# A change to a kernel

A Trainium2 kernel in raw Bass. Each change is traced through the code before it is run; then its result is given, and at the end why.

## The inputs

From the reference program:

~~~python
kernel_name = 'mk_gnn_resnorm_d4_gnn_r8_f1b6bf'
~~~

The reference program's inputs, by name, type and shape:

~~~text
x: float32 [6250, 128]
src: int32 [100000]
dst: int32 [100000]
edge_attr_128: float32 [100000, 128]
L0_gnn_w1: float32 [128, 128]
L0_gnn_b1: float32 [128]
L0_gnn_we: float32 [128, 128]
L0_gnn_be: float32 [128]
L0_gnn_eps: float32 []
L0_gnn_gn_weight: float32 [128]
L0_gnn_gn_bias: float32 [128]
L0_gnn_gn_mean_scale: float32 [128]
L1_gnn_W_w: float32 [128, 128]
L1_gnn_W_b: float32 [128]
L1_gnn_a_w: float32 [256, 1]
L1_gnn_a_b: float32 [1]
L2_gnn_Wq: float32 [128, 128]
L2_gnn_bq: float32 [128]
L2_gnn_Wk: float32 [128, 128]
L2_gnn_bk: float32 [128]
L2_gnn_Wv: float32 [128, 128]
L2_gnn_bv: float32 [128]
L3_gnn_re_w1: float32 [384, 256]
L3_gnn_re_b1: float32 [256]
L3_gnn_re_w2: float32 [256, 128]
L3_gnn_re_b2: float32 [128]
L3_gnn_oe_w1: float32 [128, 256]
L3_gnn_oe_b1: float32 [256]
L3_gnn_oe_w2: float32 [256, 128]
L3_gnn_oe_b2: float32 [128]
L3_gnn_ea_w1: float32 [256, 256]
L3_gnn_ea_b1: float32 [256]
L3_gnn_ea_w2: float32 [256, 128]
L3_gnn_ea_b2: float32 [128]
~~~

## The kernel

This version passes the check below. Parts that the changes do not touch are left out, as marked.

~~~python
from contextlib import ExitStack
import numpy as np
import concourse.bass as bass
from concourse import mybir
from concourse.alu_op_type import AluOpType as ALU
F32 = mybir.dt.float32
BF16 = mybir.dt.bfloat16
I32 = mybir.dt.int32
ACT = mybir.ActivationFunctionType
AX = mybir.AxisListType
P = 128
N, E, D = 6250, 100000, 128
HID = 256
HEADS, HD = 8, 16
NT = 50
NP = NT * P
RT = (N + P - 1) // P
ET = (E + P - 1) // P
EP = ET * P
PAD_NODE = RT * P - 1
G = 4
GROUPS = 4
U = G * GROUPS
ITERS = 2 * -(-(ET + RT - 1) // (2 * U))
RING = 64
TILE_GROUPS = -(-ET // G)
CYCLES = -(-ET // U)
TILE_COLS = (CYCLES + 1) * U
# ... lines 29 to 34 stand in the diff
def semaphores(nc, c, prefix):
    taken = []
    def take(name):
        taken.append(nc.alloc_semaphore(prefix + name))
        return taken[-1]
    def give_back():
        nc.clear_and_free_semaphores(taken)
# ... lines 42 to 62 left out
def staggered(eng, per, *stages, loads=0):
    rounds = (min(lag + count for _, lag, count in stages) - loads) // per
    def fixed(turns):
        for t in turns:
            for stage, lag, count in stages:
                if 0 <= t - lag < count:
                    stage(*divmod(t - lag, per))
    fixed(range(loads))
    with eng.Fori(0, rounds) as m:
        for t in range(loads, loads + per):
            for stage, lag, _ in stages:
                stage(m + (t - lag) // per, (t - lag) % per)
    fixed(range(loads + rounds * per, max(lag + count for _, lag, count in stages)))
def load_steps(nc, eng, row, first, top, count=U):
    _, vals = nc.values_load_multi_w_load_instructions(
        row[0:1, bass.ds(first, count)], engines=[eng.engine], min_val=0, max_val=top,
        skip_runtime_bounds_check_because="the step table is clamped to this range when it is made")
    return vals
def phase_tables(nc, k, table0, table, agg):
    with ExitStack() as c:
# ... lines 83 to 100 left out
        base = sb("t_base", [P, SB], F32)
# ... lines 102 to 121 left out
        with nc.Block() as block:
            @block.sync
            def _(sp):
# ... lines 125 to 127 left out
                first = [(k.w["L0_gnn_w1t"][:], k.small["L0_gnn_w1t"]),
# ... lines 129 to 180 left out
                def link(ins):
                    n[0] += 1
                    ins.then_inc(chain, 1)
                    v.wait_ge(chain, n[0])
# ... lines 185 to 281 left out
            def _(pe):
                pe.wait_ge(rows, 1)
                for n in range(2):
                    for b, (first, past) in enumerate(((0, 512), (512, ET))):
                        mm = pe.matmul(k.psum[:, 2 * n + b, 0:past - first], k.ones[0:1, :], pair[0:1, n, first:past],
                                       start=True, stop=True)
                mm.then_inc(spread, 1)
                def multiply(g):
# ... lines 290 to 293 left out
                    for q in range(n):
                        mm = pe.matmul(k.psum[:, 6 + g % 2, q * D:(q + 1) * D], tile_t[:, g % 2, q, :],
# ... lines 296 to 298 left out
                for g, (at, n) in enumerate(quads):
                    if g >= 2:
                        pe.wait_ge(x_copied, g - 1)
                    for q in range(n):
                        mm = pe.transpose(k.psum[:, 4 + g % 2, q * P:(q + 1) * P], k.X[:, at + q, :], k.ident[:])
# ... lines 304 to 318 left out
def phase_linear(nc, k, name, X, W, cols, bias, OUT, tables=(), also=None, scale=1.0, parts=None, extra=(),
                 storing=None, after=None):
    with ExitStack() as c:
# ... lines 322 to 325 left out
        staged, turned, copied, product, added, stored = (
# ... lines 327 to 336 left out
        with nc.Block() as block:
            @block.vector
            def _(v):
# ... lines 340 to 342 left out
                def add(i, j):
# ... lines 344 to 346 left out
                    for b, to in kinds:
                        for at in range(0, SIZES[j], fit):
# ... lines 349 to 352 left out
                            if scale == 1.0:
                                ins = v.tensor_tensor(to_n, of_n, b_n, ALU.add)
                            else:
                                ins = v.scalar_tensor_tensor(out=to_n, in0=of_n, scalar=scale, in1=b_n, op0=ALU.mult, op1=ALU.add)
# ... lines 357 to 368 left out
            def _(pe):
                pe.sem_inc(product, NG)
                def turn(i, j):
# ... lines 372 to 374 left out
                    for q in range(SIZES[j]):
                        mm = pe.transpose(k.psum[:, j, q * P:(q + 1) * P], tile[:, j, q, :], k.ident[:])
                    mm.then_inc(turned, 1)
                def multiply(i, j):
# ... lines 379 to 381 left out
                    for q in range(SIZES[j]):
                        mm = pe.matmul(k.psum[:, banks[j] + q // fit, (q % fit) * cols:(q % fit + 1) * cols],
# ... lines 384 to 387 left out
            def _(a):
# ... lines 389 to 395 left out
                def make(part):
                    def make_part(i, j):
                        if part == 0:
                            a.wait_ge(added, len(kinds) * (NG * i + j + 1 + NG))
                        else:
                            a.wait_ge(reduced[part - 1], NG * i + j + 1)
                        nc.scalar.copy(parts[:, tiles(i, j), part, :], OUT[:, tiles(i, j), :]).then_inc(parted[part], 1)
# ... lines 403 to 408 left out
            def _(sp):
                for to, of in extra:
                    sp.dma_start(to, of).then_inc(stored, 16)
                if tables:
                    def store(i, j):
                        sp.wait_ge(added, len(kinds) * (NG * i + j + 1 + NG))
# ... lines 415 to 421 left out
def vector_chain(sem, v):
    n = [0]
    def link(ins):
        n[0] += 1
        ins.then_inc(sem, 1)
        v.wait_ge(sem, n[0])
    return link
class Norm:
# ... lines 430 to 438 left out
    def vector(self, link, v, Y, OUT):
        of_cut = lambda cut: (b[:, cut] for b in (self.mean, self.half, self.root, self.shift))
        for n, cut in enumerate(self.CUTS):
            for t in range(cut.start, cut.stop):
                ins = v.bn_stats(self.stats[:, t, :], Y[:, t, :])
            ins.then_inc(self.counted, 1)
# ... lines 445 to 450 left out
            v.tensor_scalar(mean, mean, 0.5, None, ALU.mult)
            v.tensor_scalar(root, root, 1.0 / D, EPS, ALU.mult, ALU.add)
            link(v.scalar_tensor_tensor(out=half, in0=half, scalar=0.25, in1=half, op0=ALU.mult, op1=ALU.mult))
            v.tensor_tensor(root, root, half, ALU.add).then_inc(self.ask, 1)
        for n, cut in enumerate(self.CUTS):
# ... lines 456 to 458 left out
            v.scalar_tensor_tensor(out=shift, in0=mean, scalar=-1.0, in1=root, op0=ALU.mult, op1=ALU.mult).then_inc(self.known, 1)
            for t in range(cut.start, cut.start + self.ON_VECTOR):
                ins = v.tensor_scalar(OUT[:, t, :], Y[:, t, :], self.mean[:, t:t + 1], self.root[:, t:t + 1],
                                      ALU.subtract, ALU.mult)
            ins.then_inc(self.done, 1)
    def scalar(self, a, Y, OUT):
# ... lines 465 to 467 left out
        for n, cut in enumerate(self.CUTS):
            a.wait_ge(self.known, n + 1)
            for t in range(cut.start + self.ON_VECTOR, cut.stop):
                ins = self.nc.scalar.activation(OUT[:, t, :], Y[:, t, :], ACT.Identity, bias=self.shift[:, t:t + 1],
                                                scale=self.root[:, t:t + 1])
            ins.then_inc(self.scaled, 1)
def phase_conv_edges(nc, k, table, agg, room, by_src):
    with ExitStack() as c:
# ... lines 476 to 478 left out
        ring = room[:, 0:RING * D].rearrange("p (u d) -> p u d", d=D)
        rows = room[:, RING * D:(RING + U) * D].rearrange("p (u d) -> p u d", d=D)
        ea = room[:, (RING + U) * D:(RING + 2 * U) * D].rearrange("p (j e) -> p j e", e=G * P)
        oh = sb("oh", [P, 2, G, P], F32)
        ea_in = [sem(f"ea_in{j}") for j in range(GROUPS)]
        row_in = k.row_in
        ea_free, row_free, idx_ready, pool_turn = sem("ea_free"), sem("row_free"), sem("idx_ready"), sem("pool_turn")
        product, summed, msg_ready, oh_ready, spread, added = (
# ... lines 487 to 493 stand in the diff
        of_ring = lambda j: ring[:, G * j:G * j + G, :]
        with nc.Block() as block:
            @block.sync
            def _(sp):
                def load(i, j):
                    sp.wait_ge(ea_free, PER * i + j + 1)
                    sp.dma_start(ea[:, j % GROUPS, :], k.ea_t[:, bass.ds((PER * i + j) * (G * P), G * P)]
                                 ).then_inc(ea_in[j % GROUPS], 16)
                staggered(sp, PER, (load, 0, TILE_GROUPS))
            @block.gpsimd
            def _(g):
                def gather(i, j):
                    if j % GROUPS == 0:
                        g.wait_ge(idx_ready, TURNS * i + j // GROUPS + 1)
                    g.wait_ge(row_free, PER * i + j + 1)
                    g.sem_inc(pool_turn, 1)
                    for q in range(G):
                        u = G * (j % GROUPS) + q
                        g.indirect_dma_start(out=rows[:, u, :], out_offset=None, in_=table,
                                             in_offset=bass.IndirectOffsetOnAxis(ap=idx[:, j // GROUPS % 2, u:u + 1], axis=0)
                                             ).then_inc(row_in[u], 16)
                staggered(g, PER, (gather, 0, TILE_GROUPS))
            @block.tensor
            def _(pe):
                pe.sem_inc(ea_free, GROUPS)
                pe.sem_inc(spread, 2)
                regs = {}
                def edge_product(i, j):
                    n = PER * i + j
                    pe.wait_ge(summed, n + 1)
                    pe.wait_ge(ea_in[j % GROUPS], 16 * (TURNS * i + j // GROUPS) + 16)
                    for q in range(G):
                        mm = pe.matmul(k.psum[:, j % 2, q * D:(q + 1) * D], ea[:, j % GROUPS, q * P:(q + 1) * P],
                                       k.w["L0_gnn_wet"][:], start=True, stop=True)
                    mm.then_inc(product, 1)
                    pe.wait_ge(product, n + 1)
                    pe.sem_inc(ea_free, 1)
                def sum_into_nodes(i, j):
                    n = PER * i + j
                    if j % GROUPS == 0:
                        regs["slot"] = load_steps(nc, pe, k.slot, n * G, RING - 1)
                    pe.wait_ge(msg_ready, min(n + 1, TILE_GROUPS) if isinstance(n, int) else n + 1)
                    pe.wait_ge(oh_ready, n + 1)
                    pe.wait_ge(added, G * n + G)
                    for q in range(G):
                        mm = pe.matmul(k.psum[:, 2 + j % 2, q * D:(q + 1) * D], oh[:, j % 2, q, :],
                                       ring[:, bass.ds(regs["slot"][G * (j % GROUPS) + q], 1), :], start=True, stop=True)
                    mm.then_inc(spread, 1)
                staggered(pe, PER, (edge_product, 0, TILE_GROUPS), (sum_into_nodes, 1, STEP_GROUPS), loads=1)
            @block.scalar
            def _(a):
                def act(i, j):
                    a.wait_ge(summed, PER * i + j + 3)
                    nc.scalar.activation(of_ring(j), of_ring(j), ACT.Silu).then_inc(msg_ready, 1)
# ... lines 548 to 555 stand in the diff
                v.sem_inc(row_free, GROUPS)
                v.sem_inc(added, 2 * G)
                for n in range(2):
                    v.tensor_copy(idx[:, n, :], k.tile_idx[:, n * U:(n + 1) * U]).then_inc(idx_ready, 1)
                rel, hi, live = k.rel_cols[:], k.hi_cols, oh[:].rearrange("p a q d -> p (a q d)")[:, 0:ST]
                v.tensor_scalar(live, rel, 0.0, None, ALU.is_ge).then_inc(marked, 1)
                v.wait_ge(marked, 1)
                v.scalar_tensor_tensor(out=live, in0=rel, scalar=float(P), in1=live, op0=ALU.is_lt, op1=ALU.mult).then_inc(marked, 1)
                v.wait_ge(marked, 2)
                v.scalar_tensor_tensor(out=hi, in0=hi, scalar=1.0, in1=live, op0=ALU.add, op1=ALU.mult).then_inc(marked, 1)
# ... lines 566 to 568 left out
                def match_high(i, j):
                    if j % GROUPS == 0:
                        v.tensor_scalar(same_high[:], k.hi_rows[:], k.lane[:, bass.ds(TURNS * i + j // GROUPS, 1)], None,
                                        ALU.is_equal).then_inc(matched, 1)
                def count_high(i, j):
                    if j % GROUPS == 2:
                        n = TURNS * i + j // GROUPS
                        v.wait_ge(matched, n + 1)
                        v.tensor_reduce(k.count[:, :, bass.ds(n, 1)], same_high[:], AX.X, ALU.add).then_inc(counted, 1)
                def one_hot(i, j):
                    n = PER * i + j
                    v.wait_ge(spread, n + 1)
                    v.tensor_tensor(oh[:, j % 2], k.lane[:].unsqueeze(1).to_broadcast([P, G, P]),
                                    k.rel_cols[:, bass.ds(n * G, G)].unsqueeze(2).to_broadcast([P, G, P]),
                                    ALU.is_equal).then_inc(oh_ready, 1)
                def message(i, j):
                    n = PER * i + j
                    v.wait_ge(product, n + 1)
                    for q in range(G):
                        v.wait_ge(row_in[G * (j % GROUPS) + q], 16 * (TURNS * i + j // GROUPS) + 16)
# ... lines 589 to 593 left out
                def next_idx(i, j):
                    n = TURNS * i + j // GROUPS + 2
                    if j % GROUPS == GROUPS - 1 and not (isinstance(n, int) and n >= CYCLES):
                        v.tensor_copy(idx[:, j // GROUPS % 2, :], k.tile_idx[:, bass.ds(n * U, U)]).then_inc(idx_ready, 1)
                regs = {}
                def add_sums(i, j):
                    n = PER * i + j
                    if j % GROUPS == 0:
                        regs["node"] = load_steps(nc, v, k.ek[1], n * G, RT - 1)
                    v.wait_ge(spread, n + 3)
                    for q in range(G):
                        t = regs["node"][G * (j % GROUPS) + q]
                        v.wait_ge(added, G * n + q + 2 * G)
                        v.tensor_tensor(agg[:, bass.ds(t, 1), :], agg[:, bass.ds(t, 1), :],
                                        k.psum[:, 2 + j % 2:3 + j % 2, q * D:(q + 1) * D], ALU.add).then_inc(added, 1)
# ... lines 609 to 611 left out
def phase_conv_nodes(nc, k, Y, S1):
    with ExitStack() as c:
# ... lines 614 to 616 left out
        total = sb("total", [P, 2, D], F32)
# ... lines 618 to 622 left out
        with nc.Block() as block:
# ... lines 624 to 666 left out
            def _(g):
                g.wait_ge(x_used, 1)
                g.tensor_tensor(k.X[:], k.X[:], k.b["L0_gnn_gn_bias"][:].unsqueeze(1).to_broadcast(wide), ALU.add).then_inc(x_biased, 1)
            @block.tensor
            def _(pe):
                for n in range(2):
                    pe.wait_ge(want, n + 1)
                    pe.matmul(k.psum[:, n, 0:D], k.ones[:], total[:, n, :], start=True, stop=True).then_inc(have, 1)
def phase_scores_nodes(nc, k, Hs, S, S2):
    with ExitStack() as c:
# ... lines 677 to 681 left out
        def _(g):
            g.tensor_tensor(S2, Hs, a_w[1], ALU.mult).then_inc(multiplied, 1)
        @block.vector
        def _(v):
            link = vector_chain(chain, v)
            link(v.tensor_tensor(S, Hs, a_w[0], ALU.mult))
# ... lines 688 to 690 left out
def phase_order(nc, k, room):
    with ExitStack() as c:
# ... lines 693 to 700 left out
        count16 = c.enter_context(nc.sbuf_tensor("o_count16", [P, SB, NT], BF16))
        digit = c.enter_context(nc.sbuf_tensor("o_digit", [P, 3, SB * NT], BF16))
        base, base_i, part_i = take([P, SB, NT]), take([P, SB * NT], I32), take([P, 3, SB * NT], I32)
        total, tiles_f, upto, first, junk = (take([P, NT]) for _ in range(5))
        tiles_i = take([P, NT], I32)
        node, nought = take([P, SB]), take([P, NT])
# ... lines 707 to 709 left out
        with nc.Block() as block:
            @block.tensor
            def _(pe):
# ... lines 713 to 718 left out
                for j in range(SB):
                    mm = pe.matmul(of(SB), k.ones16[:], count16[:, j, :], start=(j == 0), stop=(j == SB - 1))
                mm.then_inc(summed, 1)
            @block.vector
            def _(v):
                link = vector_chain(chain, v)
# ... lines 725 to 737 stand in the diff
                link(v.tensor_scalar(part_i[:, 0, :], base_i, 12, None, ALU.arith_shift_right))
                link(v.tensor_scalar(part_i[:, 1, :], base_i, 6, 63, ALU.arith_shift_right, ALU.bitwise_and))
                link(v.tensor_scalar(part_i[:, 2, :], base_i, 63, None, ALU.bitwise_and))
                v.tensor_copy(digit[:], part_i).then_inc(digits_known, 1)
                for j in range(SB):
                    link(v.tensor_scalar(junk[:, 0:RT], upto[:, 0:RT], k.step_no[:, j:j + 1], 0.0, ALU.is_le, ALU.add,
                                         accum_out=node[:, j:j + 1]))
                v.tensor_copy(table, node).then_inc(table_known, 1)
            @block.sync
            def _(sp):
# ... lines 748 to 755 left out
                sp.dma_start(k.order[0:1, :], k.order_dram[0:1, :]).then_inc(got, 16)
                sp.wait_ge(got, 16)
                sp.wait_ge(stored, 48)
def phase_permute(nc, k, H, scores, by_src, room, room16):
    G8 = 8
    PER = U // G8
    WIDE = NT + 1
    with ExitStack() as c:
# ... lines 764 to 778 left out
        spill = room[:, U * ROW + 2 * ST:U * ROW + 2 * ST + P]
        slot_of = room[:, U * ROW + 2 * ST + P:U * ROW + 2 * ST + 2 * P].bitcast(I32)
        part = c.enter_context(nc.sbuf_tensor("p_part", [P, 4, U], F32))
# ... lines 782 to 792 left out
        with nc.Block() as block:
            @block.sync
            def _(sp):
                sp.dma_start(k.soft[:, 0:1], k.small["L1_gnn_a_b"].to_broadcast([P, 1])).then_inc(bias_in, 16)
                with sp.Fori(0, ITERS) as i:
                    for j in range(PER):
# ... lines 799 to 802 left out
                        sp.dma_start(rel[:, j, :], rel_flat[:, at].to_broadcast([P, G8 * P])).then_inc(rel_in[j], 16)
                        sp.wait_ge(lo_used, PER * i + j + 1)
                        sp.sem_inc(sp_turn, 1)
                        sp.dma_start(lo[:, j, :], lo_flat[:, at].to_broadcast([P, G8 * P])).then_inc(lo_in[j], 16)
# ... lines 807 to 810 left out
            def _(pe):
                pe.sem_inc(placed_done, PER)
                regs = {}
# ... lines 814 to 816 left out
                        regs["node"] = load_steps(nc, pe, k.ek[1], i * U, RT - 1)
# ... lines 818 to 823 left out
                def score(i, j):
# ... lines 825 to 828 left out
                    for q in range(G8):
                        cols = k.psum[:, j, q * WIDE:(q + 1) * WIDE]
                        pe.matmul(cols[:, 0:NT], is_lo[:, j, q * P:(q + 1) * P], k.src_score[:], start=True, stop=True)
                        mm = pe.matmul(cols[:, NT:WIDE], is_rel[:, j, q * P:(q + 1) * P],
                                       k.dst_score[:, bass.ds(regs["node"][G8 * j + q], 1), :], start=True, stop=True)
                    mm.then_inc(scored, 1)
                def expand(i, j):
                    n = PER * i + j
                    for h in range(2):
                        pe.wait_ge(rows_ready, 2 * n + h + 1)
                        for q in range(G * h, G * h + G):
                            mm = pe.matmul(k.psum[:, 4 + 2 * j + h, (q % G) * D:(q % G + 1) * D],
                                           is_rel[:, j, q * P:(q + 1) * P], H[:, bass.ds(regs["node"][G8 * j + q], 1), :],
                                           start=True, stop=True)
                        mm.then_inc(expanded, 1)
# ... lines 844 to 868 left out
            def _(v):
                link_no = [0]
                def link(ins):
                    link_no[0] += 1
                    ins.then_inc(preset, 1)
                    v.wait_ge(preset, link_no[0])
                v.sem_inc(rel_used, PER)
                v.sem_inc(lo_used, PER)
                v.sem_inc(scored, PER)
                v.sem_inc(read, PER)
                v.sem_inc(place_read, PER)
                v.memset(mask[:, :, :, NT:WIDE], 1.0)
# ... lines 881 to 887 stand in the diff
                link(v.scalar_tensor_tensor(out=pen, in0=k.src_cols[:], scalar=float(N), in1=far, op0=ALU.is_ge, op1=ALU.add))
                link(v.tensor_scalar(pen, pen, 0.0, NEG, ALU.is_gt, ALU.mult))
                v.wait_ge(bias_in, 16)
                def matrices(i, j):
                    v.wait_ge(rel_in[j], 16 * i + 16)
                    v.wait_ge(rows_ready, 2 * (PER * i + j) + 2)
                    v.tensor_scalar(is_rel[:, j, :], rel[:, j, :], k.part[:, 0:1], None, ALU.is_equal).then_inc(rel_used, 1)
                def make_mask(i, j):
                    n = PER * i + j
                    v.wait_ge(placed_done, n + 1)
                    v.tensor_tensor(mask[:, j, :, 0:NT], k.lane[:, 0:NT].unsqueeze(1).to_broadcast([P, G8, NT]),
                                    k.hi_cols[:, eight(i, j)].unsqueeze(2).to_broadcast([P, G8, NT]),
                                    ALU.is_equal).then_inc(mask_ready, 1)
                def pick_place(i, j):
                    n = PER * i + j
                    v.wait_ge(placed_done, n + 1 + PER)
                    v.tensor_tensor(placed[:, j], k.psum[:, 2 + j, 0:G8 * NT].rearrange("p (q n) -> p q n", q=G8),
                                    mask[:, j, :, 0:NT], ALU.mult).then_inc(place_read, 1)
                def pick_score(i, j):
                    n = PER * i + j
                    v.wait_ge(scored, n + 1 + PER)
                    v.tensor_tensor(picked[:, j].rearrange("p q n -> p (q n)"), k.psum[:, j, 0:G8 * WIDE],
                                    mask[:, j].rearrange("p q n -> p (q n)"), ALU.mult).then_inc(read, 1)
                def sum_place(i, j):
                    v.wait_ge(place_read, PER * i + j + 1 + PER)
                    v.tensor_reduce(part[:, 0, G8 * j:G8 * j + G8], placed[:, j], AX.X, ALU.add).then_inc(chain, 1)
                def sum_score(i, j):
                    v.wait_ge(read, PER * i + j + 1 + PER)
                    v.tensor_reduce(part[:, 1, G8 * j:G8 * j + G8], picked[:, j], AX.X, ALU.add).then_inc(chain, 1)
                def bias(i, j):
                    v.wait_ge(chain, 4 * (PER * i + j) + 2)
                    v.tensor_scalar(part[:, 2, G8 * j:G8 * j + G8], part[:, 1, G8 * j:G8 * j + G8], k.soft[:, 0:1], None,
                                    ALU.add).then_inc(chain, 1)
                def source(i, j):
                    v.wait_ge(slot_free, PER * i + j + 1)
                    v.scalar_tensor_tensor(out=rows[:, G8 * j:G8 * j + G8, D + 1], in0=k.hi_cols[:, eight(i, j)], scalar=-float(P),
                                           in1=k.src_cols[:, eight(i, j)], op0=ALU.mult, op1=ALU.add)
                def leak(i, j):
                    at = slice(G8 * j, G8 * j + G8)
                    v.wait_ge(chain, 4 * (PER * i + j) + 3)
                    v.scalar_tensor_tensor(out=part[:, 3, at], in0=part[:, 2, at], scalar=0.01, in1=part[:, 2, at],
                                           op0=ALU.mult, op1=ALU.max).then_inc(chain, 1)
                def where(i, j):
                    v.tensor_tensor(idx[:, G8 * j:G8 * j + G8], part[:, 0, G8 * j:G8 * j + G8], far[:, eight(i, j)], ALU.add)
                def penalty(i, j):
# ... lines 933 to 935 left out
                    v.tensor_tensor(rows[:, at, D], part[:, 3, at], pen[:, eight(i, j)], ALU.add).then_inc(ready, 1)
# ... lines 937 to 940 left out
            def _(g):
                with g.Fori(0, ITERS) as i:
                    for u in range(U):
# ... lines 944 to 949 left out
                        g.indirect_dma_start(out=by_src, out_offset=bass.IndirectOffsetOnAxis(ap=idx[:, u:u + 1], axis=0),
# ... lines 951 to 953 left out
def phase_softmax(nc, k, scores):
    with ExitStack() as c:
# ... lines 956 to 958 left out
        e = scores[:, 0:STEPS]
        with nc.Block() as block:
            @block.vector
            def _(v):
# ... lines 963 to 969 left out
                link(v.tensor_scalar(m[:, 3:4], k.psum[:, 1, 0:1], -1.0, None, ALU.mult))
# ... lines 971 to 977 left out
            @block.tensor
            def _(pe):
                pe.wait_ge(ask, 1)
                pe.matmul(k.psum[0:1, 0, 0:P], m[:, 1:2], k.ident[:], start=True, stop=True).then_inc(told, 1)
                pe.wait_ge(ask, 2)
                pe.matmul(k.psum[:, 1, 0:1], k.ones[0:1, :], m[0:1, 2:3], start=True, stop=True).then_inc(told, 1)
# ... lines 984 to 1000 stand in the diff
                with sp.Fori(0, TURNS) as i:
                    for g in range(SLOTS):
                        sp.wait_ge(product, SLOTS * i + g + 1)
                        sp.dma_start(ring[:, g * G:(g + 1) * G, :], tiled[:, bass.ds((SLOTS * i + g) * G, G), :]
                                     ).then_inc(group_in[g], 16)
            @block.scalar
            def _(a):
                def weigh(i, g):
                    a.wait_ge(group_in[g], 16 * i + 16)
                    nc.scalar.activation(weight[:, g, :], ring[:, g * G:(g + 1) * G, D], ACT.Exp,
# ... lines 1011 to 1017 stand in the diff
                pipeline(a, TURNS, SLOTS, weigh, scale)
            @block.tensor
            def _(pe):
                pe.sem_inc(product, SLOTS)
                with pe.Fori(0, TURNS) as i:
                    for g in range(SLOTS):
# ... lines 1024 to 1058 stand in the diff
        norm = Norm(nc, c, sem, "b_")
        chain = sem("chain")
        with nc.Block() as block:
            @block.vector
            def _(v):
                link = vector_chain(chain, v)
                link(v.scalar_tensor_tensor(out=Y, in0=agg, scalar=k.soft[:, 5:6], in1=k.X[:], op0=ALU.mult, op1=ALU.add))
# ... lines 1066 to 1069 left out
def phase_heads_edges(nc, k, table, Q3, agg, AW, room, before):
    with ExitStack() as c:
# ... lines 1072 to 1077 left out
        oh = sb("oh", [P, 2, G, P], F32)
# ... lines 1079 to 1085 left out
        oht_ready, oh_ready, product, kq_ready, clipped, weighed, msg_ready, spread, added, zero, chain = (
            sem(n) for n in ("oht_ready", "oh_ready", "product", "kq_ready", "clipped", "weighed", "msg_ready", "spread",
                             "added", "zero", "chain"))
        rel_flat = k.rel_rows.rearrange("(o s) e -> o (s e)", o=1)
        sums = lambda j, q: k.psum[:, 2 + 2 * (j % 2) + q // 2, (q % 2) * AW:(q % 2 + 1) * AW]
        with nc.Block() as block:
            @block.sync
            def _(sp):
                with sp.Fori(0, ITERS) as i:
                    for j in range(GROUPS):
# ... lines 1096 to 1098 left out
                        sp.dma_start(rel[:, j, :], rel_flat[:, at].to_broadcast([P, G * P])).then_inc(rel_in[j], 16)
# ... lines 1100 to 1111 left out
            def _(pe):
                regs = {}
                def expand(i, j):
                    if j == 0:
                        regs["node"] = load_steps(nc, pe, k.ek[1], i * U, RT - 1)
# ... lines 1117 to 1119 left out
                    for q in range(G):
                        for part in range(3):
                            mm = pe.matmul(k.psum[:, j % 2, q * D:(q + 1) * D], oht[:, j % 2, q * P:(q + 1) * P],
                                           Q3[:, bass.ds(regs["node"][G * j + q], 1), part, :],
                                           start=(part == 0), stop=(part == 2))
                    mm.then_inc(product, 1)
                def sum_into_nodes(i, j):
                    n = GROUPS * i + j
                    pe.wait_ge(msg_ready, n + 1 + GROUPS)
                    pe.wait_ge(oh_ready, n + 1)
                    pe.wait_ge(added, G * n + G)
                    for q in range(G):
                        mm = pe.matmul(sums(j, q), oh[:, j % 2, q, :], msg[:, j % 2, q, :], start=True, stop=True)
                    mm.then_inc(spread, 1)
                pipeline(pe, ITERS, GROUPS, expand, sum_into_nodes, lags=(0, 2))
            @block.scalar
            def _(a):
                with a.Fori(0, ITERS) as i:
                    for j in range(GROUPS):
# ... lines 1139 to 1141 left out
                        nc.scalar.activation(msg[:, j % 2, :, D:D + HEADS], score[:, j % 2], ACT.Exp).then_inc(weighed, 1)
            @block.vector
            def _(v):
                v.memset(agg, 0.0).then_inc(zero, 1)
# ... lines 1146 to 1151 left out
                v.sem_inc(added, 2 * G)
                def stage(i, j):
                    v.tensor_copy(idx[:, G * j:G * j + G], k.src_cols[:, bass.ds(i * U + G * j, G)]).then_inc(idx_ready, 1)
                for j in range(GROUPS):
                    stage(0, j)
                def expand_matrix(i, j):
                    v.wait_ge(rel_in[j], 16 * i + 16)
                    v.tensor_scalar(oht[:, j % 2, :], rel[:, j, :], k.part[:, 0:1], None, ALU.is_equal).then_inc(oht_ready, 1)
# ... lines 1160 to 1185 left out
                regs = {}
# ... lines 1187 to 1189 left out
                            regs["node"] = load_steps(nc, v, k.ek[1], i * U, RT - 1)
# ... lines 1191 to 1220 left out
def phase_relation_edges(nc, k, table, D3, agg, before):
    with ExitStack() as c:
# ... lines 1223 to 1231 left out
        oh = k.early_cols[:, 0:2 * G * P].rearrange("p (b q e) -> p b q e", b=2, q=G)
# ... lines 1233 to 1236 left out
        oht_ready, oh_ready, product, summed, msg_ready, spread, added, zero = (
# ... lines 1238 to 1240 left out
        sums = lambda j, q: k.psum[:, 4 + 2 * (j % 2) + q // 2, (q % 2) * HID:(q % 2 + 1) * HID]
        with nc.Block() as block:
# ... lines 1243 to 1268 left out
            def _(pe):
                pe.sem_inc(product, GROUPS)
                regs = {}
                def hidden_product(i, j):
                    if j == 0:
                        regs["node"] = load_steps(nc, pe, k.ek[1], i * U, RT - 1)
# ... lines 1275 to 1277 left out
                    for q in range(G):
                        pe.wait_ge(ea_in[G * j + q], 16 * i + 16)
                        pe.matmul(hidden(j, q), ea[:, G * j + q, :], k.w["L3_gnn_re_w1"][:, 2 * HID:3 * HID], start=True, stop=False)
                        for part in range(3):
                            mm = pe.matmul(hidden(j, q), oht[:, j % 2, q * P:(q + 1) * P],
# ... lines 1283 to 1286 left out
                def sum_into_nodes(i, j):
# ... lines 1288 to 1291 left out
                    for q in range(G):
                        mm = pe.matmul(sums(j, q), oh[:, j % 2, q, :], msg[:, j % 2, q, :], start=True, stop=True)
# ... lines 1294 to 1302 left out
            def _(v):
# ... lines 1304 to 1334 left out
                regs = {}
# ... lines 1336 to 1338 left out
                            regs["node"] = load_steps(nc, v, k.ek[1], i * U, RT - 1)
# ... lines 1340 to 1348 left out
def phase_update_nodes(nc, k, x_kept, agg, Y, room):
    with ExitStack() as c:
# ... lines 1351 to 1367 left out
        weighed, folded, fold_copied, deg_turned, row_made, staged, turned, copied, hidden, active, product, added = (
            sem(n) for n in ("weighed", "folded", "fold_copied", "deg_turned", "row_made", "staged", "turned", "copied",
                             "hidden", "active", "product", "added"))
        x_in = [sem(f"x_in{n}") for n in range(2)]
        bank = lambda j, h: (k.psum[:, (3, 5, 7)[j] + h, 0:SIZES[j] * P] if SIZES[j] == 4 else
                             k.psum[:, (3, 5, 7)[j], h * SIZES[j] * P:(h + 1) * SIZES[j] * P])
        tiles = lambda i, j: bass.ds(ROUND * i + BASES[j], SIZES[j])
        with nc.Block() as block:
# ... lines 1376 to 1384 left out
            def _(pe):
# ... lines 1386 to 1389 left out
                for h in range(2):
                    mm = pe.matmul(k.psum[:, 4, h:h + 1], b_in[:, h * P:(h + 1) * P], re_b2[:], start=True, stop=True)
                mm.then_inc(folded, 1)
                def turn(i, j):
                    n = NG * i + j
                    pe.wait_ge(staged, n + 1)
                    for f in range(3):
                        pe.wait_ge(copied, 3 * n + f + 1)
                        for q in range(SIZES[j]):
                            mm = pe.transpose(k.psum[:, f, q * P:(q + 1) * P], tile[j][:, f, q * P:(q + 1) * P], k.ident[:])
                        mm.then_inc(turned, 1)
                def hide(i, j):
# ... lines 1402 to 1405 left out
                    for h in range(2):
                        half = slice(h * P, (h + 1) * P)
                        for f in range(3):
                            mm = pe.matmul(bank(j, h), w_in[:, f, half], tile_t[j][:, f, :], start=(f == 0), stop=(f == 2))
                        mm.then_inc(hidden, 1)
                def out(i, j):
                    n = NG * i + j
                    pe.wait_ge(active, 2 * n + 2)
                    for q in range(SIZES[j]):
                        for h in range(2):
                            mm = pe.matmul(bank(j, 0)[:, q * D:(q + 1) * D], hid[:, h, q * P:(q + 1) * P], w_out[:, h, :],
                                           start=(h == 0), stop=(h == 1))
                    mm.then_inc(product, 1)
                pipeline(pe, ROUNDS, NG, out, hide, turn, lags=(3, 1, 0))
            @block.scalar
            def _(a):
                def activate(i, j):
                    n = NG * i + j
                    for h in range(2):
                        a.wait_ge(weighed, 2 * n + h + 1)
# ... lines 1426 to 1429 left out
            def _(v):
# ... lines 1431 to 1436 left out
                v.sem_inc(added, NG)
                v.wait_ge(x_in[0], 16)
                def stage(i, j):
# ... lines 1440 to 1442 left out
                    for f in range(2):
                        ins = v.tensor_copy(tile[j][:, 1 + f, :].rearrange("p (t d) -> p t d", d=P),
                                            agg[:, tiles(i, j), f * P:(f + 1) * P])
                    ins.then_inc(staged, 1)
# ... lines 1447 to 1450 left out
                def weigh(i, j):
# ... lines 1452 to 1454 left out
                    for h in range(2):
                        v.wait_ge(hidden, 2 * n + h + 1)
                        v.scalar_tensor_tensor(out=hid[:, h, 0:SIZES[j] * P],
                                               in0=deg_rows[:, bass.ds((ROUND * i + BASES[j]) * P, SIZES[j] * P)],
                                               scalar=w_deg[:, h:h + 1], in1=bank(j, h), op0=ALU.mult, op1=ALU.add).then_inc(weighed, 1)
                def add(i, j):
                    v.wait_ge(product, NG * i + j + 2)
                    v.tensor_tensor(Y[:, tiles(i, j), :], bank(j, 0).rearrange("p (t d) -> p t d", d=D),
                                    b_out[:].unsqueeze(1).to_broadcast([P, SIZES[j], D]), ALU.add).then_inc(added, 1)
                def residual(i, j):
                    v.wait_ge(added, NG * i + j + 1 + NG)
# ... lines 1466 to 1499 left out
def build(nc, ap, out):
# ... lines 1501 to 1503 left out
    dram = lambda n, s, d: nc.dram_tensor(n, s, d, kind="Internal").ap()
    k.ek_dram = dram("ek_dram", (2, ST), I32)
    k.deg_dram = dram("deg_dram", (NT, P), F32)
    k.rel_rows = dram("rel_rows", (ST, P), BF16)
    k.digit_dram = dram("digit_dram", (3, ST, NT), BF16)
    k.order_dram = dram("order_dram", (1, ST), I32)
    k.lo_rows = dram("lo_rows", (ST, P), BF16)
    table0 = dram("table0", (NP, D), F32)
# ... lines 1512 to 1518 stand in the diff
        k.psum = c.enter_context(nc.psum_tensor("psum", [P, 8, 512], F32))
        k.lane_i, k.part_i = sb("lane_i", [P, P], I32), sb("part_i", [P, 1], I32)
        k.lane, k.part, k.minus_part = sb("lane", [P, P], F32), sb("part", [P, 1], F32), sb("minus_part", [P, 1], F32)
        k.ident, k.ones = sb("ident", [P, P], F32), sb("ones", [P, P], F32)
        k.earlier, k.ones16, k.worth = sb("earlier", [P, P], BF16), sb("ones16", [P, P], BF16), sb("worth", [P, P], BF16)
        k.worth_of, k.step_no = sb("worth_of", [P, 4], F32), sb("step_no", [P, SB], F32)
        k.hi_rows, k.count = sb("hi_rows", [P, SB, P], BF16), sb("count", [P, SB, ITERS], F32)
        k.soft, k.fill = sb("soft", [P, 8], F32), sb("fill", [P, ROW], F32)
        k.degree = sb("degree", [P, NT], F32)
        k.is_node = sb("is_node", [P, NT - RT + 1], F32)
# ... lines 1529 to 1532 left out
        k.order = k.slot
# ... lines 1534 to 1551 left out
        agg = half1(0)
        phase_tables(nc, k, tiled(table0), half1(1), agg)
# ... lines 1554 to 1575 left out
        AW = D + HEADS + 1
# ... lines 1577 to 1620 left out
~~~

## The check

Each version is built for the chip and then run in the instruction-level simulator with its race detector on. The run must end, and the outputs must be finite and agree with the reference within bounds. A version can fail by a data race, a semaphore race, a deadlock, NaN or inf, wrong values, a read of memory that it has not written, or a refusal by the build. The simulator fills memory that was never written with NaN and refuses most reads of bytes that still belong to an earlier tile.

## Change 1, to the kernel above

~~~diff
--- before.py
+++ after.py
@@ -29,6 +29,10 @@
 STEPS = ITERS * U
 SB = -(-(STEPS + U) // P)
 ST = SB * P
+PAIR = 2
+SLOTS = 10
+SORTED = PAIR * ((EP + RT * (PAIR * P - 1)) // (PAIR * P))
+SORTED = SLOTS * G * -(-SORTED // (SLOTS * G))
 ROW = D + 2
 EPS = 1e-5
 NEG = -3.0e38
@@ -487,7 +491,7 @@
             sem(n) for n in ("product", "summed", "msg_ready", "oh_ready", "spread", "added"))
         same_high = sb("same_high", [P, SB, P], BF16)
         matched, counted, marked, fill_done = sem("matched"), sem("counted"), sem("marked"), sem("fill_done")
-        filled = by_src[0:STEPS * P, :].rearrange("(t p) d -> p t d", p=P)
+        filled = by_src[0:SORTED * P, :].rearrange("(t p) d -> p t d", p=P)
         PER = RING // G
         TURNS = PER // GROUPS
         STEP_GROUPS = STEPS // G
@@ -548,8 +552,8 @@
                 def fill(i, j):
                     nc.scalar.dma_start(filled[:, bass.ds((PER * i + j) * G, G), :],
                                         k.fill[:].unsqueeze(1).to_broadcast([P, G, ROW])).then_inc(fill_done, 16)
-                staggered(a, PER, (act, 0, TILE_GROUPS), (fill, 0, STEP_GROUPS))
-                a.wait_ge(fill_done, 16 * STEP_GROUPS)
+                staggered(a, PER, (act, 0, TILE_GROUPS), (fill, 0, SORTED // G))
+                a.wait_ge(fill_done, 16 * (SORTED // G))
             @block.vector
             def _(v):
                 v.sem_inc(summed, 2)
@@ -725,13 +729,13 @@
                 link(v.memset(nought, 0.0))
                 v.tensor_copy(count16[:], k.count[:, :, 0:NT]).then_inc(cast, 1)
                 v.wait_ge(summed, 1)
-                link(v.tensor_scalar(total, k.psum[:, 0, SB * NT:(SB + 1) * NT], float(P - 1), None, ALU.add))
+                link(v.tensor_scalar(total, k.psum[:, 0, SB * NT:(SB + 1) * NT], float(PAIR * P - 1), None, ALU.add))
                 link(v.tensor_copy(tiles_i, total))
-                link(v.tensor_scalar(tiles_i, tiles_i, 7, None, ALU.arith_shift_right))
+                link(v.tensor_scalar(tiles_i, tiles_i, 8, None, ALU.arith_shift_right))
                 link(v.tensor_copy(tiles_f, tiles_i))
                 link(v.tensor_tensor_scan(upto, tiles_f, nought, 0.0, ALU.add, ALU.add))
                 link(v.tensor_tensor(first, upto, tiles_f, ALU.subtract))
-                link(v.scalar_tensor_tensor(out=base, in0=first.unsqueeze(1).to_broadcast([P, SB, NT]), scalar=float(P),
+                link(v.scalar_tensor_tensor(out=base, in0=first.unsqueeze(1).to_broadcast([P, SB, NT]), scalar=float(PAIR * P),
                                             in1=k.psum[:, 0, 0:SB * NT].rearrange("p (j h) -> p j h", h=NT),
                                             op0=ALU.mult, op1=ALU.add))
                 link(v.tensor_copy(base_i, base.rearrange("p j h -> p (j h)")))
@@ -881,7 +885,7 @@
                 link(v.tensor_scalar(slot_of, k.lane_i[:], U - 1, None, ALU.bitwise_and))
                 link(v.tensor_copy(spill, slot_of))
                 link(v.tensor_scalar(spill, spill, float(P), None, ALU.mult))
-                link(v.tensor_scalar(spill, spill, k.part[:, 0:1], float(STEPS * P), ALU.add, ALU.add))
+                link(v.tensor_scalar(spill, spill, k.part[:, 0:1], float(SORTED * P), ALU.add, ALU.add))
                 link(v.scalar_tensor_tensor(out=far.rearrange("p (b e) -> p b e", e=P),
                                             in0=k.hi_cols.rearrange("p (b e) -> p b e", e=P), scalar=0.0,
                                             in1=spill.unsqueeze(1).to_broadcast([P, SB, P]), op0=ALU.is_lt, op1=ALU.mult))
@@ -984,17 +988,19 @@
                 pe.wait_ge(expd, 1)
                 pe.matmul(k.psum[:, 2, 0:1], k.ones[:], m[:, 4:5], start=True, stop=True).then_inc(told, 1)
 def phase_attend(nc, k, by_src, agg, room):
-    SLOTS = 8
-    TURNS = STEPS // (SLOTS * G)
+    TURNS = SORTED // (SLOTS * G)
+    PAIRS = G // PAIR
+    ON_SCALAR = G - 1
     with ExitStack() as c:
         sem = semaphores(nc, c, "a_")
         ring = room[:, 0:SLOTS * G * ROW].rearrange("p (s d) -> p s d", d=ROW)
         oh = room[:, SLOTS * G * ROW:SLOTS * G * (ROW + P)].rearrange("p (b q e) -> p b q e", b=SLOTS, q=G)
         weight = c.enter_context(nc.sbuf_tensor("a_weight", [P, SLOTS, G], F32))
-        tiled = by_src[0:STEPS * P, :].rearrange("(t p) d -> p t d", p=P)
+        tiled = by_src[0:SORTED * P, :].rearrange("(t p) d -> p t d", p=P)
         group_in = [sem(f"group_in{n}") for n in range(SLOTS)]
         weighed, scaled, oh_ready, product, added, zero = (
             sem(n) for n in ("weighed", "scaled", "oh_ready", "product", "added", "zero"))
+        sums = lambda g, h: k.psum[:, g // 2:g // 2 + 1, (g % 2) * PAIRS * D + h * D:(g % 2) * PAIRS * D + (h + 1) * D]
         with nc.Block() as block:
             @block.sync
             def _(sp):
@@ -1011,7 +1017,7 @@
                                          bias=k.soft[:, 3:4]).then_inc(weighed, 1)
                 def scale(i, g):
                     a.wait_ge(weighed, SLOTS * i + g + 1)
-                    for q in range(G):
+                    for q in range(ON_SCALAR):
                         ins = nc.scalar.activation(ring[:, g * G + q, 0:D], ring[:, g * G + q, 0:D], ACT.Copy,
                                                    scale=weight[:, g, q:q + 1])
                     ins.then_inc(scaled, 1)
@@ -1024,35 +1030,39 @@
                         n = SLOTS * i + g
                         pe.wait_ge(oh_ready, n + 1)
                         pe.wait_ge(scaled, n + 1)
-                        pe.wait_ge(added, G * n + G)
+                        pe.wait_ge(added, PAIRS * n + PAIRS)
                         for q in range(G):
-                            mm = pe.matmul(k.psum[:, g, q * D:(q + 1) * D], oh[:, g, q, :], ring[:, g * G + q, 0:D],
-                                           start=True, stop=True)
+                            mm = pe.matmul(sums(g, q // PAIR)[:, 0, :], oh[:, g, q, :], ring[:, g * G + q, 0:D],
+                                           start=(q % PAIR == 0), stop=(q % PAIR == PAIR - 1))
                         mm.then_inc(product, 1)
             @block.vector
             def _(v):
                 v.memset(agg, 0.0).then_inc(zero, 1)
                 v.wait_ge(zero, 1)
-                v.sem_inc(added, SLOTS * G)
+                v.sem_inc(added, SLOTS * PAIRS)
                 regs = {}
                 def one_hot(i, g):
                     v.wait_ge(group_in[g], 16 * i + 16)
                     v.wait_ge(product, SLOTS * i + g + 1)
-                    v.tensor_tensor(oh[:, g], k.lane[:].unsqueeze(1).to_broadcast([P, G, P]),
-                                    ring[:, g * G:(g + 1) * G, D + 1:D + 2].to_broadcast([P, G, P]),
-                                    ALU.is_equal).then_inc(oh_ready, 1)
+                    v.tensor_tensor(oh[:, g, 0:ON_SCALAR], k.lane[:].unsqueeze(1).to_broadcast([P, ON_SCALAR, P]),
+                                    ring[:, g * G:g * G + ON_SCALAR, D + 1:D + 2].to_broadcast([P, ON_SCALAR, P]),
+                                    ALU.is_equal)
+                    v.wait_ge(weighed, SLOTS * i + g + 1)
+                    for q in range(ON_SCALAR, G):
+                        ins = v.tensor_scalar(oh[:, g, q, :], k.lane[:], ring[:, g * G + q, D + 1:D + 2], weight[:, g, q:q + 1],
+                                              ALU.is_equal, ALU.mult)
+                    ins.then_inc(oh_ready, 1)
                 def add(i, g):
                     n = SLOTS * i + g
-                    if g * G % U == 0:
-                        regs["node"] = load_steps(nc, v, k.order, n * G, NT - 1)
+                    if g == 0:
+                        regs["node"] = load_steps(nc, v, k.order, n * PAIRS, NT - 1, SLOTS * PAIRS)
                     v.wait_ge(product, n + 1 + SLOTS)
-                    for q in range(G):
-                        t = bass.ds(regs["node"][g * G % U + q], 1)
-                        v.wait_ge(added, G * n + q + SLOTS * G)
-                        v.tensor_tensor(agg[:, t, :], agg[:, t, :], k.psum[:, g:g + 1, q * D:(q + 1) * D],
-                                        ALU.add).then_inc(added, 1)
+                    for h in range(PAIRS):
+                        t = bass.ds(regs["node"][g * PAIRS + h], 1)
+                        v.wait_ge(added, PAIRS * n + h + SLOTS * PAIRS)
+                        v.tensor_tensor(agg[:, t, :], agg[:, t, :], sums(g, h), ALU.add).then_inc(added, 1)
                 pipeline(v, TURNS, SLOTS, one_hot, add, lags=(0, 3), loads=3)
-                v.wait_ge(added, STEPS + SLOTS * G)
+                v.wait_ge(added, PAIRS * (SORTED // G) + SLOTS * PAIRS)
 def phase_attend_nodes(nc, k, agg, Y):
     with ExitStack() as c:
         sem = semaphores(nc, c, "b_")
@@ -1512,7 +1522,7 @@
     table_kv = dram("table_kv", (NP, 2 * D), F32)
     table_ps = dram("table_ps", (NP, HID), F32)
     x_dram = dram("x_dram", (NP, D), F32)
-    by_src = dram("by_src", ((STEPS + U) * P, ROW), F32)
+    by_src = dram("by_src", ((SORTED + U) * P, ROW), F32)
     tiled = lambda t: t.rearrange("(t p) d -> p t d", p=P)
     with ExitStack() as c:
         sb = lambda n, s, d: c.enter_context(nc.sbuf_tensor(n, s, d))
~~~

### Trace

1. The diff, hunk by hunk.
- Constants: new PAIR, SLOTS, SORTED.
- phase_conv_edges: the `filled` view, the number of `fill` DMAs, the final `fill_done` wait.
- phase_order: rounding constant, shift 7 to 8, scale P to 256; `total`, `tiles_i`, `base`.
- phase_permute: the spill offset uses SORTED.
- phase_attend: 10 slots, `room` carve-up, PSUM `sums` in banks 0 to 4, accumulated pairs, `scale` on three of four tiles, the fourth weighted in its one-hot, `added` counts, 20 registers per load.
- build: size of `by_src`.

2. Sizes. N=6250 gives RT=49; ET=782, EP=100096, ITERS=52, STEPS=832, SB=7, ST=896. SORTED: 100096+49*255=112591, //256=439, times 2=878, rounded up to a multiple of 40 gives 880. The real need is at most (100096+49*255)/256, which is 439 pairs, and 440 are provided. TURNS is 22 exactly, with 220 groups and 440 pairs. `order` has 896 entries, so index 439 is inside.

3. `fill`. `staggered(a, PER, (act, 0, TILE_GROUPS), (fill, 0, SORTED // G))` has counts 196 and 220; the loop takes 196//16=12 rounds. The tail runs t=192..219, with `act` stopping at 195. The last slice begins at 219*4=876 and ends at 880. The final wait is 16*220=3520, equal to what 220 DMAs add. Every row below 880*128 is therefore written before it can be read.

4. Spill. The largest index is 880*128+15*128+127=114687; `by_src` has 896*128=114688 rows. The value is exact in fp32. The index digits are split by 12 and 6 bits: 114687>>12 is 27 and the others are at most 63, all exact in bf16. The scatter's last argument lines are left out, so a bound there cannot be traced.

5. Order. `tiles_i` becomes (count+255)>>8, the number of pairs of a node tile; `first*256` is the first row of the run. `node` counts the `upto` values at or below a step, so entry s names the tile of pair s. Past the last pair it is 49, within `NT - 1` and inside agg's 50 tiles. Both tiles of one pair belong to one node tile, since every run begins at a multiple of 256 rows. The index basis agrees with `n * PAIRS`.

6. Loads. At g=0, `load_steps(..., n * PAIRS, NT - 1, SLOTS * PAIRS)` reads 20 entries: turn 0 reads 0..19, turn 11 reads 220..239, turn 21 reads 420..439. `regs["node"][g * PAIRS + h]` has maximum index 19. With lag 3 and `loads=3`, add runs g=0..9 in order within the body. Twenty live registers replace two successive loads of 16; no printed limit forbids this.

7. Room. 40*(130+128)=10320 fp32 columns, against 8256 before. phase_conv_edges carves (64+32)*128=12288 from its `room`. The attend caller is left out, so whether it is the same buffer cannot be read. No fault follows from the printed lines.

8. Semaphore counts. `added` starts at 20, `product` at 10. For n=0, PE wants added 2, add wants 20 and 21. For n=10, PE wants 22, which is both adds of group 0, the former user of its columns. For n=219, add wants 458 and 459. The end wait is 2*220+20=460, exactly reached. Is there a cycle? Vector one_hot(t) wants the product of t-10 and `weighed` of t; add(t-4) already stands before it. PE at t-10 needs add(t-20). `weighed` depends only on `group_in`, itself on product t-10. No cycle.

9. Does the shared `oh_ready` cover the first instruction, which has no increment? `tensor_tensor` writes q=0..2, then `tensor_scalar` writes q=3 and increments. The Trainium skill states that VectorE's queue is strict FIFO and that the next operation does not start until the pipeline drains, so the later completion covers the earlier write. The last instruction reads neither output of its predecessor.

10. New read of `weight[:, g, 3]` on VectorE. The write is ordered by `v.wait_ge(weighed, SLOTS * i + g + 1)`. The overwrite in the next turn waits for `group_in`, which waits for `product`, which waits for `oh_ready`, after the read. Both pointer scalars are fp32, so they share one dtype, as the engine requires. Tile q=3 stays unscaled in `ring`; PE reaches it after `oh_ready`, which follows the `group_in` wait. Its weight enters through the one-hot, so the sum is the same. Filler rows take the same weight in the one-hot instead of in the row.

11. Accumulation. For q=0,1 the flags are start then stop, for q=2,3 again. The second start clears the bits of the whole bank, but the first pair is already complete and clearing does not touch data. Groups g and g+1 sharing a bank are also issued in sequence on PE. No open group loses a bit.

12. Bank sharing. `sums(g, h)` places groups 0 and 1 in bank 0, columns 0..255 and 256..511. Can VectorE read group 0 while PE writes group 1? Of PE's counts, add(0) waits only for `product` 11; PE at group 1 waits for `oh_ready` 2, `scaled` 2 and `added` 4, already met. Nothing orders that pair. The bytes are disjoint. The Trainium skill says a TensorE write and a VectorE read in one bank and quadrant collide on hardware even at different columns, so this is a real exposure.

13. Would the check raise it? In phase_update_nodes, `bank(j, h)` puts both halves of j=2 in bank 7 (size 4 would need bank 8 for h=1). PE increments `hidden` after h=0 and goes straight to h=1; VectorE waits `2 * n + h + 1` and reads h=0. That code shows the same unordered disjoint-column pattern and passes, though left-out lines 1452 to 1454 could hold a wait. This weakens the suspicion without removing it.

14. Weighing. Counts, shapes, indices and byte-level orders close. The riskiest new access is the read of `sums(g, h)` beside PE's write of the neighbouring group; its own columns are closed by `v.wait_ge(product, n + 1 + SLOTS)` and `pe.wait_ge(added, PAIRS * n + PAIRS)`. The bank sharing would give a bank conflict if the detector works per bank; the existing update phase suggests that it works per byte. A pass is the likelier outcome, with a bank conflict as the main alternative.

Verdict before the run: it passes the check (chance of passing: 66 in 100).

### Result

The version failed with a data race.

~~~text
PsumBankConflict: PSUM bank conflict (core 0): DVE READ(psum) and the earlier PE WRITE(psum) both use PSUM bank 0, partitions 0-31, and nothing orders them: the earlier instruction is PE instruction #4586 and engine DVE is only synchronized with PE instructions through #4582.
Prior Instruction I-6768 :  PE Matmult out=[dt.float32@psum_set+384:[[4096, 128], [1, 128]]] in=[dt.float32@R3_set+910:[[19200, 128], [1, 128]], dt.float32@R3_set+6096:[[19200, 128], [1, 128]]] start_tensor_calc=False stop_tensor_calc=True tile_size=(128, 128) tile_position=(0, 0)  update:S[a_product]++1
Current Instruction I-6966 : DVE TensorTensor out=[dt.float32@R1_set:R[DVE_tmp_6971][[12800, 128], [1, 128]]] in=[dt.float32@R1_set:R[DVE_tmp_6971][[12800, 128], [1, 128]], dt.float32@psum_set:[[4096, 128], [1, 128]]] op=AluOpType.add  update:S[a_added]++1
~~~

## Trying a fix

Step 12 found this. The DVE read at `psum` offset 0 is group 0, pair 0; PE's write at 384, with `ring` offset 910 = 7*130, is group 1, tile 3. Both use bank 0. PE needs `added` 4 there, but 20 is preset.

~~~diff
--- before.py
+++ after.py
@@ -1001,5 +1001,6 @@
         weighed, scaled, oh_ready, product, added, zero = (
             sem(n) for n in ("weighed", "scaled", "oh_ready", "product", "added", "zero"))
-        sums = lambda g, h: k.psum[:, g // 2:g // 2 + 1, (g % 2) * PAIRS * D + h * D:(g % 2) * PAIRS * D + (h + 1) * D]
+        HALF = SLOTS // 2
+        sums = lambda g, h: k.psum[:, g % HALF:g % HALF + 1, (g // HALF * PAIRS + h) * D:(g // HALF * PAIRS + h + 1) * D]
         with nc.Block() as block:
             @block.sync
@@ -1031,5 +1032,5 @@
                         pe.wait_ge(oh_ready, n + 1)
                         pe.wait_ge(scaled, n + 1)
-                        pe.wait_ge(added, PAIRS * n + PAIRS)
+                        pe.wait_ge(added, PAIRS * (n + 1 + HALF))
                         for q in range(G):
                             mm = pe.matmul(sums(g, q // PAIR)[:, 0, :], oh[:, g, q, :], ring[:, g * G + q, 0:D],
~~~

Groups n and n-5 now share a bank, and PE at n waits for `added` 2n+12, exactly both adds of n-5. The read of n already waits for its product. Groups 0 to 4 pass on the preset 20; group 5 needs 22. Vector issues add(n-5) before one_hot(n), so no cycle arises. Columns still end at 512. What remains is a fault hidden behind the first, such as the uncounted first one-hot instruction. Chance of passing: 88 in 100.

The patched version passed the check.

The run confirms that the new bank layout and the longer `added` wait together close the conflict; neither was tested alone, and nothing was run on a chip. It is a cure that keeps pairs and ten slots. It gives up some freedom: PE now follows the adds of five groups back, not ten. Keeping `sums` with waits on both engines is another place to mend, not run.

## Why change 1 failed

A PE write and a DVE access in one PSUM bank and partition range must be ordered, even at different columns. The message states it, and the Trainium skill's PSUM page says the same. Before the change, `k.psum[:, g, q * D:(q + 1) * D]` gave each of eight groups its own bank, and `added`, preset to `SLOTS * G`, held PE back until the adds of that bank's former group were done. A run on a chip could go wrong where the two accesses overlap in time: the page reports a collision error and wrong reads at disjoint columns.

The trace in hindsight. Step 12 had the fault and the skill page's rule against it. Step 13 then discounted it because `bank(j, h)` in phase_update_nodes looked alike. It took PE and VectorE to overlap there without a wait, while the opening lines of `weigh` were not in view, and step 14 inferred a detector that works per byte.

Step 9 leans on the drain as ordering the earlier write. The page that it cites calls that drain no data-visibility fence. The patched version keeps those lines, so the check accepts them; the chip case was not run.

Step 4 mixes two values: the digits are split from `base_i`, not from the spill index 114687. The conclusion is unharmed.

To carry over. When a change packs two groups into one PSUM bank, check that each PE write there is ordered, before or after, against the adds of every group in that bank, not only those of the earlier user of its columns. Either engine may hold the wait: PE for the adds, as in the patch, or the adds for PE's write. An unordered pair found this way should not be set aside by analogy with code whose waits are not in view.
